# A change to a kernel

A Trainium2 kernel in raw Bass. Each change is traced through the code before it is run; then its result is given, and at the end why.

## The inputs

The reference program's inputs, by name, type and shape:

~~~text
x: float32 [2, 512, 128]
ctx_1024: float32 [2, 77, 128]
fside_BxSxS2_0: float32 [2, 512, 77]
mask_BxSxS2_ik1: int32 [2, 512, 77]
g_xattn: float32 [1]
g_ffn: float32 [1]
L0_xattn_wq_k: float32 [128, 128]
L0_xattn_wq_b: float32 [128]
L0_xattn_wk_k: float32 [128, 128]
L0_xattn_wk_b: float32 [128]
L0_xattn_wv_k: float32 [128, 128]
L0_xattn_wv_b: float32 [128]
L0_xattn_wo_k: float32 [128, 128]
L0_xattn_wo_b: float32 [128]
L0_ffn_ln_gamma: float32 [128]
L0_ffn_ln_beta: float32 [128]
L0_ffn_router_w: float32 [128, 8]
L0_ffn_gate_up_w: float32 [8, 128, 1024]
L0_ffn_down_w: float32 [8, 512, 128]
L0_ffn_shared_gate_up_w: float32 [128, 256]
L0_ffn_shared_down_w: float32 [128, 128]
~~~

## The kernel

This version passes the check below. Parts that the changes do not touch are left out, as marked.

~~~python
from contextlib import ExitStack
import concourse.bass as bass
from concourse import mybir
ALU = mybir.AluOpType
ACT = mybir.ActivationFunctionType
F32 = mybir.dt.float32
F32R = mybir.dt.float32r
BF16 = mybir.dt.bfloat16
I32 = mybir.dt.int32
U32 = mybir.dt.uint32
AX_X = mybir.AxisListType.X
def gated_block(nc, x, ctx_in, group_prob, mask, g_xattn, g_ffn, wq, bq, wk, bk, wv, bv, wo, bo,
                ln_gamma, ln_beta, router_w, gate_up_w, down_w, sh_gate_up_w, sh_down_w, out):
    P = 128
    B, S, D = x.shape
    S2 = ctx_in.shape[1]
    KP = S2 + S2 % 2
    H, DH = 16, D // 16
    G = 4
    HG = H // G
    TPB = S // P
    NT = B * TPB
    TOK = B * S
    E, F = down_w.shape[0], down_w.shape[1]
    FS = sh_down_w.shape[0]
    FC = F // P
    TOPK = 2
    PAIRS = TOPK * NT
# ... lines 29 to 34 stand in the diff
    gp_tiles = group_prob.rearrange("b (t p) k -> p (b t) k", p=P)
    mask_tiles = mask.rearrange("b (t p) k -> p (b t) k", p=P)
    out_tiles = out.rearrange("b (t p) d -> p (b t) d", p=P)
    normed_dram = nc.dram_tensor("normed_rows", (TOK, D), F32, kind="Internal").ap()
    chosen_dram = nc.dram_tensor("chosen_rows", (TOPK * TOK + SLOT_TILES * P, D), F32, kind="Internal").ap()
# ... lines 40 to 56 stand in the diff
        down_sb = sb("down_sb", [P, E * FC * D])
        shgu_sb = sb("shgu_sb", [P, 2 * FS])
        shdown_sb = sb("shdown_sb", [P, D])
        ident = sb("ident", [P, P])
        ident_r = sb("ident_r", [P, P], F32R)
# ... lines 62 to 108 stand in the diff
        rstd2 = sb("rstd2", [P, NT])
        veps3 = sb("veps3", [P, NT])
# ... lines 111 to 113 left out
        x2T = zT
# ... lines 115 to 124 left out
        wgt_g = sb("wgt_g", [P, TOPK, NT])
# ... lines 126 to 134 left out
        slot_f = sb("slot_f", [P, PAIRS])
        slot_i = sb("slot_i", [P, PAIRS], I32)
        sj_i = sb("sj_i", [P, PAIRS], I32)
# ... lines 138 to 147 stand in the diff
        past = sb("past", [P, JC, E])
        exp_f = sb("exp_f", [P, JC])
# ... lines 150 to 156 stand in the diff
        xgT = sb("xgT", [P, 2, P])
        gate = sb("gate", [P, 2, F])
        silu = sb("silu", [P, 2, F])
# ... lines 160 to 172 stand in the diff
            shg_ps shc_s shsilu_s shh_s shd_ps base_s
            xg_s0 xg_s1 xgT_ps xgT_s gu_ps clip_s silu_s hid_s hT_ps hT_s yy_ps yy_s
# ... lines 175 to 178 left out
        def _(sp):
            sp.dma_start(x_sb[:, 0:TPB, :], x_tiles[:, 0:TPB, :]).then_inc(s["x_in0"], 16)
            sp.dma_start(wq_sb[:], wq).then_inc(s["q_in"], 16)
            sp.dma_start(x_sb[:, TPB:NT, :], x_tiles[:, TPB:NT, :]).then_inc(s["x_in1"], 16)
            sp.dma_start(gp_sb[:], gp_tiles).then_inc(s["gp_in"], 16)
            sp.dma_start(wo_sb[:], wo).then_inc(s["small_in"], 16)
            sp.dma_start(router_sb[:], router_w).then_inc(s["small_in"], 16)
            sp.dma_start(shgu_sb[:], sh_gate_up_w).then_inc(s["sh_in"], 16)
            sp.dma_start(shdown_sb[:], sh_down_w).then_inc(s["sh_in"], 16)
            for e in range(E):
                sp.dma_start(gu_sb[:, e * 2 * F:(e + 1) * 2 * F], gate_up_w[e]).then_inc(s["w_in"], 16)
                sp.dma_start(down_sb[:, e * FC * D:(e + 1) * FC * D].rearrange("p (c d) -> p c d", c=FC),
                             down_w[e].rearrange("(c p) d -> p c d", p=P)).then_inc(s["w_in"], 16)
# ... lines 192 to 198 stand in the diff
            sp.wait_ge(s["out_s"], 16)
        @block.gpsimd
        def _(pool):
            pool.memset(neghalf[:], -0.5).then_inc(s["const"], 1)
            pool.memset(ident[:], 0.0).then_inc(s["const"], 1)
            pool.wait_ge(s["const"], 2)
            pool.affine_select(out=ident[:], in_=ident[:], compare_op=ALU.not_equal, fill=1.0, base=0,
                               pattern=[[-1, P]], channel_multiplier=1).then_inc(s["ident_s"], 1)
            pool.iota(part_i[:], [[0, HG]], base=0, channel_multiplier=1).then_inc(s["iota_s"], 1)
            pool.iota(iota_i[:], [[1, P]], base=0, channel_multiplier=0).then_inc(s["iota_s"], 1)
# ... lines 209 to 216 stand in the diff
            pool.memset(earlier[:], 1.0).then_inc(s["const"], 1)
            pool.memset(upto[:], 1.0).then_inc(s["const"], 1)
            pool.wait_ge(s["const"], 5)
            pool.affine_select(out=earlier[:], in_=earlier[:], compare_op=ALU.is_gt, fill=0.0, base=0,
# ... lines 221 to 226 stand in the diff
                pool.wait_ge(s["exp_s"], t + 1)
                if t >= 2:
                    pool.wait_ge(s["pt_ps"], HG * (t - 1))
                pool.tensor_tensor(prob[:, u], expd[:, u], gp_sb[:, t:t + 1, :].to_broadcast([P, H, S2]),
                                   ALU.mult).then_inc(s["prob_s"], 1)
# ... lines 232 to 236 left out
            pool.wait_ge(s["list_s"], 3)
# ... lines 238 to 254 left out
        def _(act):
            act.dma_start(ctx_sb[:], ctx_in.rearrange("b k d -> k b d")).then_inc(s["ctx_in"], 16)
# ... lines 257 to 280 stand in the diff
                u = t % 2
                act.wait_ge(s["shift_s"], t + 1)
# ... lines 283 to 285 left out
                act.activation(expd[:, u], shifted[:, u], ACT.Exp).then_inc(s["exp_s"], 1)
            def back_tile(t):
                u = t % 2
                for i in range(HG):
                    act.wait_ge(s["pt_ps"], HG * t + i + 1)
                    if i == 0 and t >= 2:
                        act.wait_ge(s["o_ps"], t - 1)
                    evac(probT[0:S2, u, i], bank[4 + i % 2][0:S2, :].rearrange("p (g q) -> p g q", g=G))\
                        .then_inc(s["pt_sb"], 1)
# ... lines 295 to 310 stand in the diff
                act.wait_ge(s["shc_s"], b + 1)
                act.activation(sh_silu[:, b * S:(b + 1) * S], sh_gate[:, b * S:(b + 1) * S], ACT.Silu)\
                    .then_inc(s["shsilu_s"], 1)
            def silu_tile(j, u):
                act.wait_ge(s["clip_s"], j + 1)
# ... lines 316 to 322 stand in the diff
                               ACT.Copy, scale=wslot[:, bass.ds(j, 1)]).then_inc(s["yy_s"], 1)
            act.wait_ge(s["list_s"], 3)
# ... lines 325 to 340 left out
        def _(pe):
            pe.wait_ge(s["ident_s"], 1)
            pe.wait_ge(s["ctx_in"], 16)
            for b in range(B):
                m = pe.transpose(bank[2][:, b * S2:(b + 1) * S2], ctx_sb[:, b, :], ident[0:S2, 0:S2])
# ... lines 346 to 367 stand in the diff
                    pe.wait_ge(s["identr_s"], 1)
# ... lines 369 to 396 stand in the diff
                    if k >= 2:
                        pe.wait_ge(s["pt_sb"], k - 1)
                    for g in range(G):
                        m = pe.transpose(bank[4 + i % 2][0:S2, g * P:(g + 1) * P], prob[:, u, G * g + i, :], ident[:])
# ... lines 401 to 410 stand in the diff
                turn(0)
                turn(1)
                for i in range(HG):
                    m = weigh(i)
                    if i + 2 < HG:
# ... lines 416 to 430 stand in the diff
                if 2 <= t < NT + 2:
# ... lines 432 to 434 left out
            for b in range(B):
                pe.wait_ge(s["z2_s"], TPB * (b + 1))
# ... lines 437 to 439 left out
            for t in range(NT):
                if t % TPB == 0:
                    pe.wait_ge(s["x2_s"], t // TPB + 1)
                m = pe.matmul(bank[2][:, t * E:(t + 1) * E], x2T[:, t * P:(t + 1) * P], router_sb[:],
                              start=True, stop=True)
            m.then_inc(s["log_ps"], 1)
# ... lines 446 to 453 stand in the diff
            for t in range(NT - 1):
                n = NT - 1 - t
                pe.matmul(bank[3][:, (t + 1) * E:NT * E], ones[:], member[:, t:t + 1, :].to_broadcast([P, n, E]),
# ... lines 457 to 459 left out
            m.then_inc(s["rank_ps"], 1)
# ... lines 461 to 469 stand in the diff
                pe.wait_ge(s["shh_s"], b + 1)
                for t in range(TPB):
                    m = pe.matmul(bank[b][:, t * D:(t + 1) * D], sh_hT[:, (b * TPB + t) * P:(b * TPB + t + 1) * P],
                                  shdown_sb[:], start=True, stop=True)
                m.then_inc(s["shd_ps"], 1)
            def rows_tile(j, u, nth):
# ... lines 476 to 478 left out
                pe.transpose(bank[0][:, 0:P], xg[:, u], ident[:]).then_inc(s["xgT_ps"], 1)
            def gate_up_tile(j, u):
                e = pe.value_load(exp_i[0:1, bass.ds(j, 1)], min_val=0, max_val=E - 1)
# ... lines 482 to 490 stand in the diff
                if not isinstance(j, int) or j > 0:
                    pe.wait_ge(s["hT_s"], j)
# ... lines 493 to 495 left out
            def down_tile(j, u):
                e = pe.value_load(exp_i[0:1, bass.ds(j, 1)], min_val=0, max_val=E - 1)
                pe.wait_ge(s["hT_s"], j + 1)
# ... lines 499 to 507 left out
            pe.wait_ge(s["list_s"], 3)
# ... lines 509 to 533 left out
        def _(dve):
            steps = [0]
            def step(ins):
                steps[0] += 1
                ins.then_inc(s["dstep"], 1)
                dve.wait_ge(s["dstep"], steps[0])
            def layer_stats(b, src, st, mv, name_st):
                for t in range(b * TPB, (b + 1) * TPB):
                    dve.bn_stats(st[:, t, :], src[:, t, :]).then_inc(s[name_st], 1)
                for t in range(b * TPB, (b + 1) * TPB):
                    dve.wait_ge(s[name_st], t + 1)
                    dve.bn_aggr(mv[:, t, :], st[:, t, :]).then_inc(s["mv_s"], 1)
            for b in range(B):
                dve.wait_ge(s[f"x_in{b}"], 16)
# ... lines 548 to 555 stand in the diff
            step(dve.tensor_scalar(neg[:], mask_sb[:], -1.0, 1e9, ALU.add, ALU.mult))
            dve.tensor_copy(neg_hi[:, :, 0:S2], neg[:]).then_inc(s["neghi_s"], 1)
            dve.wait_ge(s["neghi_s"], 1)
            dve.tensor_tensor(neg_lo[:, :, 0:S2], neg[:], neg_hi[:, :, 0:S2].bitcast(F32), ALU.subtract)\
                .then_inc(s["neglo_s"], 1)
            dve.wait_ge(s["ident_s"], 1)
            dve.tensor_copy(ident_r[:], ident[:]).then_inc(s["identr_s"], 1)
            dve.wait_ge(s["rstd_s"], 1)
            for t in range(NT):
                dve.tensor_scalar(z_sb[:, t, :], x_sb[:, t, :], meanvar[:, t, 0:1], rstd[:, t:t + 1],
# ... lines 566 to 582 stand in the diff
            for b in range(B):
                for i in range(HG):
                    dve.tensor_tensor(
                        v_pad[:, b, :, i, i, :],
# ... lines 587 to 596 stand in the diff
                dve.tensor_reduce(sums[:, u, :], expd[:, u], AX_X, ALU.add).then_inc(s["sum_s"], 1)
                dve.wait_ge(s["sum_s"], t + 1)
                dve.reciprocal(rsum[:, u, :], sums[:, u, :]).then_inc(s["rsum_s"], 1)
                dve.wait_ge(s["rsum_s"], t + 1)
                if t >= 2:
                    dve.wait_ge(s["r_ps"], t - 1)
                dve.tensor_copy(rsum_wide[:, u], rsum[:, u, :].rearrange("p (h a) -> p h a", a=1)
                                .to_broadcast([P, H, DH])).then_inc(s["rwide_s"], 1)
            def normalise(t):
                u = t % 2
# ... lines 607 to 648 stand in the diff
                dve.bn_aggr(meanvar2[:, t, :], stats2[:, t, :]).then_inc(s["mv2_s"], 1)
            dve.wait_ge(s["mv2_s"], NT)
            dve.tensor_scalar(veps2[:], meanvar2[:, :, 1], EPS, None, ALU.add).then_inc(s["ve2_s"], 1)
# ... lines 652 to 654 left out
            dve.tensor_scalar(veps3[:], rr[:], EPS, None, ALU.add).then_inc(s["ve3_s"], 1)
            dve.wait_ge(s["ve3_s"], 1)
            dve.wait_ge(s["rs3_s"], 1)
            step(dve.tensor_tensor(rr[:], rstd2[:], rstd3[:], ALU.mult))
# ... lines 659 to 667 stand in the diff
            step(dve.tensor_copy(logit[:], bank[2][:, 0:NT * E].rearrange("p (t e) -> p t e", t=NT)))
# ... lines 669 to 673 left out
            dve.tensor_tensor(gap[:], best[:, :, 1], best[:, :, 0], ALU.subtract).then_inc(s["gap_s"], 1)
            step(m)
            step(dve.tensor_copy(choice_f[:], best_i[:, :, 0:TOPK].rearrange("p t k -> p k t")))
            for k in range(TOPK):
                m = dve.tensor_tensor(onehot[:, k], iota_f[:, 0:E].rearrange("p (a e) -> p a e", a=1)
                                      .to_broadcast([P, NT, E]),
                                      choice_f[:, k, :].rearrange("p (t a) -> p t a", a=1).to_broadcast([P, NT, E]),
                                      ALU.is_equal)
            step(m)
# ... lines 683 to 695 stand in the diff
            step(dve.tensor_copy(tiles_f[:], tiles_i[:]))
# ... lines 697 to 709 left out
            step(dve.tensor_copy(slot_i[:], slot_f[:]))
            dve.tensor_scalar(sj_i[:], slot_i[:], 7, None, ALU.logical_shift_right)
# ... lines 712 to 729 stand in the diff
            step(dve.tensor_reduce(exp_f[:], past[:], AX_X, ALU.add))
# ... lines 731 to 744 stand in the diff
                dve.scalar_tensor_tensor(out=base[:, t, :], in0=bank[b][:, (t % TPB) * D:(t % TPB + 1) * D],
                                         scalar=tanh_g[:, 1:2], in1=x1[:, t, :], op0=ALU.mult, op1=ALU.add)\
                    .then_inc(s["base_s"], 1)
            def rows_copy(j, u):
# ... lines 749 to 767 stand in the diff
            hid_tile(0, 0)
# ... lines 769 to 779 left out
            dve.tensor_tensor(sum1[:], base[:], chosen[:, 0], ALU.add).then_inc(s["sum1_s"], 1)
            dve.wait_ge(s["sum1_s"], 1)
            dve.tensor_tensor(result[:], sum1[:], chosen[:, 1], ALU.add).then_inc(s["result_s"], 1)
# ... lines 783 to 786 left out
def kernel(**inputs):
# ... lines 788 to 797 left out
    shape = inputs["x"].shape
# ... lines 799 to 802 left out
~~~

## The check

Each version is built for the chip and then run in the instruction-level simulator with its race detector on. The run must end, and the outputs must be finite and agree with the reference within bounds. A version can fail by a data race, a semaphore race, a deadlock, NaN or inf, wrong values, a read of memory that it has not written, or a refusal by the build. The simulator fills memory that was never written with NaN and refuses most reads of bytes that still belong to an earlier tile.

## Change 1, to the kernel above

~~~diff
--- before.py
+++ after.py
@@ -29,6 +29,7 @@
     SLOT_TILES = TOK * TOPK // P + E - 1
     JC = SLOT_TILES + SLOT_TILES % 2
     EPS = 1e-5
+    SP = 3 * P // G
     QSCALE = float(DH) ** -0.5
     assert D == P and FS == P and H == G * HG and HG * KP <= 512
     x_tiles = x.rearrange("b (t p) d -> p (b t) d", p=P)
@@ -40,17 +41,17 @@
     with ExitStack() as ctx:
         def sb(name, shape, dt=F32):
             return ctx.enter_context(nc.sbuf_tensor(name, shape, dt))
+        attention = ExitStack()
+        def at(name, shape, dt=F32):
+            return attention.enter_context(nc.sbuf_tensor(name, shape, dt))
         def sem(name):
             return ctx.enter_context(nc.semaphore(name))
-        bank = [ctx.enter_context(nc.psum_tensor(f"bank{i}", [P, 512], F32)) for i in range(8)]
+        quad = ctx.enter_context(nc.psum_tensor("banks0to3", [P, 4, 512], F32))
+        bank = [quad[:, i, :] for i in range(4)] + \
+            [ctx.enter_context(nc.psum_tensor(f"bank{i}", [P, 512], F32))[:] for i in range(4, 8)]
         x_sb = sb("x_sb", [P, NT, D])
-        ctx_sb = sb("ctx_sb", [S2, B, D])
-        gp_sb = sb("gp_sb", [P, NT, S2])
-        mask_sb = sb("mask_sb", [P, NT, S2], I32)
-        wq_sb, wk_sb, wv_sb, wo_sb = (sb(n, [P, D]) for n in ("wq_sb", "wk_sb", "wv_sb", "wo_sb"))
-        col_sb = sb("col_sb", [P, 4])
-        bv_sb = sb("bv_sb", [S2, D])
-        bo_sb = sb("bo_sb", [P, D])
+        wo_sb = sb("wo_sb", [P, D])
+        col_sb = sb("col_sb", [P, 2])
         gates_sb = sb("gates_sb", [P, 2])
         router_sb = sb("router_sb", [P, E])
         gu_sb = sb("gu_sb", [P, E * 2 * F])
@@ -62,47 +63,56 @@
         earlier = sb("earlier", [P, P], BF16)
         ones = sb("ones", [P, P], BF16)
         upto = sb("upto", [P, E, E])
-        part_i = sb("part_i", [P, HG], I32)
-        part_b = sb("part_b", [P, HG], I32)
-        part_c = sb("part_c", [P, HG], I32)
-        headsel = sb("headsel", [P, HG])
         iota_i = sb("iota_i", [P, P], I32)
         iota_f = sb("iota_f", [P, P])
-        tok_i = sb("tok_i", [P, PAIRS], I32)
-        tok_f = sb("tok_f", [P, PAIRS])
         row_i = sb("row_i", [P, PAIRS], I32)
         row_f = sb("row_f", [P, PAIRS])
         dump_i = sb("dump_i", [P, JC], I32)
         dump_f = sb("dump_f", [P, JC])
         neghalf = sb("neghalf", [P, NT])
-        stats = sb("stats", [P, NT, 6])
-        meanvar = sb("meanvar", [P, NT, 2])
-        veps = sb("veps", [P, NT])
-        rstd = sb("rstd", [P, NT])
         z_sb = sb("z_sb", [P, NT, D])
         zT = sb("zT", [P, TOK])
-        qT = sb("qT", [P, TOK])
-        bq_scaled = sb("bq_scaled", [P, 1])
-        ctxT = sb("ctxT", [P, B, S2])
-        kT = sb("kT", [P, B, S2])
-        kblock = sb("kblock", [P, B, HG, KP])
-        v_pad = sb("v_pad", [S2, B, G, HG, HG, DH])
-        neg = sb("neg", [P, NT, S2])
-        neg_hi = sb("neg_hi", [P, NT, KP], F32R)
-        neg_lo = sb("neg_lo", [P, NT, KP], F32R)
         tanh_g = sb("tanh_g", [P, 2])
         xb = sb("xb", [P, NT, D])
-        top = sb("top", [P, 2, H])
-        shifted = sb("shifted", [P, 2, H, S2])
-        expd = sb("expd", [P, 2, H, S2])
-        prob = sb("prob", [P, 2, H, S2])
-        probT = sb("probT", [P, 2, HG, G, P])
-        sums = sb("sums", [P, 2, H])
-        rsum = sb("rsum", [P, 2, H])
-        rsum_wide = sb("rsum_wide", [P, 2, H, DH])
-        rsumT = sb("rsumT", [P, 2, P])
-        attT = sb("attT", [P, 2, P])
         x1 = sb("x1", [P, NT, D])
+        ctx_sb = at("ctx_sb", [S2, B, D])
+        gp_sb = at("gp_sb", [P, NT, S2])
+        mask_sb = at("mask_sb", [P, NT, S2], I32)
+        wq_sb, wk_sb, wv_sb = (at(n, [P, D]) for n in ("wq_sb", "wk_sb", "wv_sb"))
+        wq3 = at("wq3", [P, G, 3, P // G])
+        wk3 = at("wk3", [P, G, 3, P // G])
+        bq_sb = at("bq_sb", [SP, G])
+        bk_sb = at("bk_sb", [SP, G])
+        bv_sb = at("bv_sb", [S2, D])
+        bo_sb = at("bo_sb", [P, D])
+        part_i = at("part_i", [SP, HG], I32)
+        part_b = at("part_b", [SP, HG], I32)
+        headsel = at("headsel", [SP, HG])
+        stats = at("stats", [P, NT, 6])
+        meanvar = at("meanvar", [P, NT, 2])
+        veps = at("veps", [P, NT])
+        rstd = at("rstd", [P, NT])
+        q_stack = at("q_stack", [SP, G, TOK], F32R)
+        ctxT = at("ctxT", [P, B, S2])
+        k_full = at("k_full", [SP, G, B, S2])
+        k_hi = at("k_hi", [SP, G, B, S2], F32R)
+        k_stack = at("k_stack", [SP, G, B, HG, KP], F32R)
+        v_pad = at("v_pad", [S2, B, G, HG, HG, DH])
+        neg = at("neg", [P, NT, S2])
+        neg_hi = at("neg_hi", [P, NT, KP], F32R)
+        neg_lo = at("neg_lo", [P, NT, KP], F32R)
+        bo_g = at("bo_g", [P, D])
+        top = at("top", [P, 2, H])
+        shifted = at("shifted", [P, 2, H, S2])
+        expd = at("expd", [P, 2, H, S2])
+        prob = at("prob", [P, 2, H, S2])
+        probT = at("probT", [P, 2, HG, G, P])
+        sums = at("sums", [P, 2, H])
+        rsum = at("rsum", [P, 2, H])
+        rsum_wide = at("rsum_wide", [P, 2, H, DH])
+        rsumT = at("rsumT", [P, 2, P])
+        attT = at("attT", [P, 2, P])
+        attention.close()
         stats2 = sb("stats2", [P, NT, 6])
         meanvar2 = sb("meanvar2", [P, NT, 2])
         veps2 = sb("veps2", [P, NT])
@@ -138,10 +148,15 @@
         sr_i = sb("sr_i", [P, PAIRS], I32)
         sj_f = sb("sj_f", [P, PAIRS])
         sr_f = sb("sr_f", [P, PAIRS])
-        hot_r = probT[:, 0].rearrange("p i g q -> p (i g) q")
+        hot_rt = sb("hot_r", [P, PAIRS, P], F32R)
+        hot_r = hot_rt[:]
         hot_j = sb("hot_j", [P, PAIRS, JC])
-        vals = sb("vals", [P, PAIRS, 3])
-        hot_v = sb("hot_v", [P, PAIRS, 3, JC])
+        w_hi = sb("w_hi", [P, PAIRS], F32R)
+        vals = sb("vals", [P, PAIRS, 4])
+        hot_v = sb("hot_v", [P, PAIRS, 4, JC], F32R)
+        row_l = sb("row_l", [P, JC])
+        row_li = sb("row_li", [P, JC], I32)
+        used = sb("used", [P, JC])
         gidx = sb("gidx", [P, JC], I32)
         sidx = sb("sidx", [P, JC], I32)
         wslot = sb("wslot", [P, JC])
@@ -150,7 +165,7 @@
         exp_c = sb("exp_c", [P, JC])
         exp_i = sb("exp_i", [P, JC], I32)
         sh_gate = sb("sh_gate", [P, TOK])
-        sh_silu = qT
+        sh_silu = sb("sh_silu", [P, TOK])
         sh_hT = sb("sh_hT", [P, TOK])
         base = sb("base", [P, NT, D])
         xg = sb("xg", [P, 2, D])
@@ -160,13 +175,13 @@
         hid = sb("hid", [P, 2, F])
         hidT = sb("hidT", [P, 2, F])
         y_all = sb("y_all", [P, SLOT_TILES, D])
-        chosen = hot_r.rearrange("p (k t) d -> p k t d", k=TOPK)
+        chosen = sb("chosen", [P, TOPK, NT, D])
         sum1 = xb
         result = x_sb
-        names = """x_in0 x_in1 ctx_in kv_in q_in col_in gp_in mask_in small_in sh_in gate_in
+        names = """x_in0 x_in1 ctx_in kv_in q_in col_in bias_in gp_in mask_in small_in sh_in gate_in
             w_in const iota_s headsel_s ident_s identr_s
-            stats_s mv_s veps_s rstd_s z_s zT_ps zT_sb q_ps qT_s bqs_s
-            ctxT_ps ctxT_sb k_ps kT_s kb_s kz_s v_ps vz_s v_s neg_s negz_s neghi_s neglo_s tanh_s xb_s
+            stats_s mv_s veps_s rstd_s z_s zT_ps zT_sb q_ps qhi_s qlo_s
+            ctxT_ps ctxT_sb wq3_s wk3_s k_ps kf_s khi_s klo_s ks_s kz_s v_ps vz_s v_s neg_s negz_s neghi_s neglo_s tanh_s bog_s xb_s hotr_s
             score_s max_s shift_s exp_s prob_s pt_ps pt_sb o_ps r_ps r_sb sum_s rsum_s rwide_s
             att_s y_ps x1_s st2_s mv2_s ve2_s rs2_s ve3_s rs3_s rr_s z2_s z2_out x2_ps x2_s
             log_ps dstep gap_s egap_s member_s rank_ps cnt_ps vals_s list_ps list_s expert_s
@@ -192,7 +207,7 @@
             sp.wait_ge(s["z2_s"], NT)
             sp.dma_start(normed_dram.rearrange("(t p) d -> p t d", p=P), z2[:]).then_inc(s["z2_out"], 16)
             sp.wait_ge(s["scat_s"], 16 * SLOT_TILES)
-            sp.dma_start(chosen, chosen_dram[0:TOPK * TOK, :].rearrange("(k t p) d -> p k t d", k=TOPK, p=P))\
+            sp.dma_start(chosen[:], chosen_dram[0:TOPK * TOK, :].rearrange("(k t p) d -> p k t d", k=TOPK, p=P))\
                 .then_inc(s["chosen_s"], 16)
             sp.wait_ge(s["result_s"], 1)
             sp.dma_start(out_tiles, result[:]).then_inc(s["out_s"], 16)
@@ -209,8 +224,7 @@
             pool.wait_ge(s["veps_s"], 1)
             pool.tensor_tensor(rstd[:], veps[:], neghalf[:], ALU.pow).then_inc(s["rstd_s"], 1)
             pool.memset(v_pad[:], 0.0).then_inc(s["vz_s"], 1)
-            pool.memset(kblock[:], 0.0).then_inc(s["kz_s"], 1)
-            pool.iota(tok_i[:], [[0, TOPK], [P, NT]], base=0, channel_multiplier=1).then_inc(s["iota_s"], 1)
+            pool.memset(k_stack[:, :, :, :, S2:KP].bitcast(F32), 0.0).then_inc(s["kz_s"], 1)
             pool.iota(row_i[:], [[TOK, TOPK], [P, NT]], base=0, channel_multiplier=1).then_inc(s["iota_s"], 1)
             pool.iota(dump_i[:], [[P, JC]], base=TOPK * TOK, channel_multiplier=1).then_inc(s["iota_s"], 1)
             pool.memset(ones[:], 1.0).then_inc(s["const"], 1)
@@ -221,6 +235,11 @@
                                pattern=[[1, P]], channel_multiplier=-1).then_inc(s["const"], 1)
             pool.affine_select(out=upto[:], in_=upto[:], compare_op=ALU.is_ge, fill=0.0, base=0,
                                pattern=[[1, E], [-1, E]], channel_multiplier=0).then_inc(s["const"], 1)
+            pool.wait_ge(s["bog_s"], 1)
+            pool.wait_ge(s["x_in0"], 16)
+            pool.wait_ge(s["x_in1"], 16)
+            pool.tensor_tensor(xb[:], x_sb[:], bo_g[:].rearrange("p (a d) -> p a d", a=1).to_broadcast([P, NT, D]),
+                               ALU.add).then_inc(s["xb_s"], 1)
             pool.wait_ge(s["gp_in"], 16)
             for t in range(NT):
                 u = t % 2
@@ -257,24 +276,37 @@
             act.dma_start(wk_sb[:], wk).then_inc(s["kv_in"], 16)
             act.dma_start(wv_sb[:], wv).then_inc(s["kv_in"], 16)
             act.dma_start(bv_sb[:], bv.rearrange("(a d) -> a d", a=1).to_broadcast([S2, D])).then_inc(s["kv_in"], 16)
-            for n, v in enumerate((bq, bk, ln_gamma, ln_beta)):
-                act.dma_start(col_sb[:, n:n + 1], v.rearrange("(d a) -> d a", a=1)).then_inc(s["col_in"], 16)
+            for dst, v in ((bk_sb, bk), (bq_sb, bq)):
+                for a in range(3):
+                    with nc.allow_non_contiguous_dma(reason="a bias on the partitions of its rows"):
+                        act.dma_start(dst[32 * a:32 * a + 32, :], v.rearrange("(g r) -> r g", g=G))\
+                            .then_inc(s["bias_in"], 16)
             act.dma_start(mask_sb[:], mask_tiles).then_inc(s["mask_in"], 16)
             act.dma_start(gates_sb[:, 0:1], g_xattn.rearrange("(a d) -> a d", a=1).to_broadcast([P, 1])).then_inc(s["gate_in"], 16)
             act.dma_start(gates_sb[:, 1:2], g_ffn.rearrange("(a d) -> a d", a=1).to_broadcast([P, 1])).then_inc(s["gate_in"], 16)
+            for n, v in enumerate((ln_gamma, ln_beta)):
+                act.dma_start(col_sb[:, n:n + 1], v.rearrange("(d a) -> d a", a=1)).then_inc(s["col_in"], 16)
             act.dma_start(bo_sb[:], bo.rearrange("(a d) -> a d", a=1).to_broadcast([P, D])).then_inc(s["gate_in"], 16)
             def evac(dst, src):
                 return act.activation(dst, src, ACT.Copy)
+            def thrice(dst, src):
+                return act.activation(dst[:], src[:].rearrange("p (g a r) -> p g a r", g=G, a=1)
+                                      .to_broadcast([P, G, 3, P // G]), ACT.Copy)
+            act.wait_ge(s["kv_in"], 48)
+            thrice(wk3, wk_sb).then_inc(s["wk3_s"], 1)
             act.wait_ge(s["ctxT_ps"], 1)
             evac(ctxT[:], bank[2][:, 0:B * S2].rearrange("p (b k) -> p b k", b=B)).then_inc(s["ctxT_sb"], 1)
+            act.wait_ge(s["q_in"], 16)
+            thrice(wq3, wq_sb).then_inc(s["wq3_s"], 1)
             for b in range(B):
                 act.wait_ge(s["zT_ps"], b + 1)
-                evac(zT[:, b * S:(b + 1) * S], bank[b][:]).then_inc(s["zT_sb"], 1)
+                evac(zT[:, b * S:(b + 1) * S], bank[4 + b]).then_inc(s["zT_sb"], 1)
                 if b == 0:
-                    act.wait_ge(s["bqs_s"], 1)
-                act.wait_ge(s["q_ps"], b + 1)
-                act.activation(qT[:, b * S:(b + 1) * S], bank[4 + b][:], ACT.Identity, bias=bq_scaled[:, 0:1],
-                               scale=QSCALE).then_inc(s["qT_s"], 1)
+                    act.wait_ge(s["bias_in"], 96)
+                for g in range(G):
+                    act.wait_ge(s["q_ps"], b * G + g + 1)
+                    act.activation(q_stack[:, g, b * S:(b + 1) * S], bank[g][0:SP, :], ACT.Identity,
+                                   bias=bq_sb[:, g:g + 1]).then_inc(s["qhi_s"], 1)
             act.wait_ge(s["gate_in"], 48)
             act.activation(tanh_g[:], gates_sb[:], ACT.Tanh).then_inc(s["tanh_s"], 1)
             def exp_tile(t):
@@ -295,16 +327,16 @@
                 act.wait_ge(s["r_ps"], t + 1)
                 if t >= 2:
                     act.wait_ge(s["att_s"], t - 1)
-                evac(rsumT[:, u], bank[6][:, P:2 * P]).then_inc(s["r_sb"], 1)
-            for t in range(NT + 1):
+                evac(rsumT[:, u], bank[6 + u][:, P:2 * P]).then_inc(s["r_sb"], 1)
+            for t in range(NT + 2):
+                if t >= 2:
+                    back_tile(t - 2)
                 if t < NT:
                     exp_tile(t)
-                if t >= 1:
-                    back_tile(t - 1)
             for b in range(B):
                 act.wait_ge(s["x2_ps"], b + 1)
-                act.activation(x2T[:, b * S:(b + 1) * S], bank[b][:], ACT.Identity, bias=col_sb[:, 3:4],
-                               scale=col_sb[:, 2:3]).then_inc(s["x2_s"], 1)
+                act.activation(x2T[:, b * S:(b + 1) * S], bank[b], ACT.Identity, bias=col_sb[:, 1:2],
+                               scale=col_sb[:, 0:1]).then_inc(s["x2_s"], 1)
             act.wait_ge(s["gap_s"], 1)
             act.activation(egap[:], gap[:], ACT.Exp).then_inc(s["egap_s"], 1)
             for b in range(B):
@@ -316,7 +348,7 @@
                 act.activation(silu[:, u], gate[:, u], ACT.Silu).then_inc(s["silu_s"], 1)
             def hidT_tile(j, u):
                 act.wait_ge(s["hT_ps"], j + 1)
-                evac(hidT[:, u], bank[6][:]).then_inc(s["hT_s"], 1)
+                evac(hidT[:, u], bank[6]).then_inc(s["hT_s"], 1)
             def y_tile(j, u):
                 act.wait_ge(s["yy_ps"], j + 1)
                 act.activation(y_all[:, bass.ds(j, 1), :].rearrange("p a d -> p (a d)"), bank[7][:, 0:D],
@@ -346,22 +378,31 @@
             m.then_inc(s["ctxT_ps"], 1)
             pe.wait_ge(s["ctxT_sb"], 1)
             pe.wait_ge(s["kv_in"], 48)
-            pe.matmul(bank[3][:, 0:B * S2], wk_sb[:], ctxT[:].rearrange("p b k -> p (b k)"), start=True, stop=True)\
-                .then_inc(s["k_ps"], 1)
+            pe.wait_ge(s["wk3_s"], 1)
+            for g in range(G):
+                m = pe.matmul(bank[4 + g // 2][0:SP, (g % 2) * B * S2:(g % 2 + 1) * B * S2],
+                              wk3[:, g].rearrange("p a r -> p (a r)"),
+                              ctxT[:].rearrange("p b k -> p (b k)"), start=True, stop=True)
+            m.then_inc(s["k_ps"], 1)
             for b in range(B):
                 m = pe.matmul(bank[6 + b][0:S2, 0:D], ctxT[:, b, :], wv_sb[:], start=True, stop=True)
             m.then_inc(s["v_ps"], 1)
+            pe.wait_ge(s["kf_s"], 1)
             for b in range(B):
                 pe.wait_ge(s["z_s"], TPB * (b + 1))
                 for t in range(TPB):
-                    m = pe.transpose(bank[b][:, t * P:(t + 1) * P], z_sb[:, b * TPB + t, :], ident[:])
+                    m = pe.transpose(bank[4 + b][:, t * P:(t + 1) * P], z_sb[:, b * TPB + t, :], ident[:])
                 m.then_inc(s["zT_ps"], 1)
+            pe.wait_ge(s["wq3_s"], 1)
             for b in range(B):
                 pe.wait_ge(s["zT_sb"], b + 1)
-                if b == 0:
-                    pe.wait_ge(s["q_in"], 16)
-                pe.matmul(bank[4 + b][:], wq_sb[:], zT[:, b * S:(b + 1) * S], start=True, stop=True)\
-                    .then_inc(s["q_ps"], 1)
+                for g in range(G):
+                    if b > 0:
+                        pe.wait_ge(s["qlo_s"], (b - 1) * G + g + 1)
+                        pe.wait_ge(s["qhi_s"], (b - 1) * G + g + 1)
+                    pe.matmul(bank[g][0:SP, :],
+                              wq3[:, g].rearrange("p a r -> p (a r)"),
+                              zT[:, b * S:(b + 1) * S], start=True, stop=True).then_inc(s["q_ps"], 1)
             def scores(t):
                 b = t // TPB
                 if t == 0:
@@ -369,28 +410,25 @@
                     pe.wait_ge(s["neglo_s"], 1)
                     pe.wait_ge(s["neghi_s"], 1)
                     pe.wait_ge(s["negz_s"], 2)
-                    pe.wait_ge(s["zT_sb"], B)
-                    pe.wait_ge(s["kT_s"], 1)
-                    pe.wait_ge(s["kb_s"], B)
-                if t % TPB == 0:
-                    pe.wait_ge(s["qT_s"], b + 1)
-                if t >= 1:
+                    pe.wait_ge(s["ks_s"], G)
+                    pe.wait_ge(s["kz_s"], 1)
+                    pe.wait_ge(s["qlo_s"], B * G)
+                    pe.wait_ge(s["qhi_s"], B * G)
+                else:
                     pe.wait_ge(s["shift_s"], t)
                 for g in range(G):
                     dst = bank[g][:, 0:HG * KP]
                     for n, part in enumerate((neg_hi, neg_lo)):
                         pe.matmul(dst, ident_r[:], part[:, t:t + 1, :].to_broadcast([P, HG, KP]),
                                   start=(n == 0), stop=False)
-                for g in range(G):
-                    r = slice(32 * g, 32 * g + 32)
-                    m = pe.matmul(bank[g][:, 0:HG * KP], qT[r, t * P:(t + 1) * P],
-                                  kblock[r, b].rearrange("p i k -> p (i k)"), start=False, stop=True)
+                    m = pe.matmul(dst, q_stack[:, g, t * P:(t + 1) * P],
+                                  k_stack[:, g, b].rearrange("p i k -> p (i k)"), start=False, stop=True)
                 m.then_inc(s["score_s"], 1)
             def attend(t):
                 b, u = t // TPB, t % 2
                 pe.wait_ge(s["prob_s"], t + 1)
                 if t == 0:
-                    pe.wait_ge(s["qT_s"], B)
+                    pe.wait_ge(s["zT_sb"], B)
                     pe.wait_ge(s["v_s"], B * HG)
                 def turn(i):
                     k = HG * t + i
@@ -401,10 +439,10 @@
                     m.then_inc(s["pt_ps"], 1)
                 def weigh(i):
                     pe.wait_ge(s["pt_sb"], HG * t + i + 1)
-                    if i == 0 and t >= 1:
-                        pe.wait_ge(s["att_s"], t)
+                    if i == 0 and t >= 2:
+                        pe.wait_ge(s["x1_s"], t - 1)
                     for g in range(G):
-                        m = pe.matmul(bank[6][32 * g:32 * g + 32, 0:P],
+                        m = pe.matmul(bank[6 + u][32 * g:32 * g + 32, 0:P],
                                       v_pad[:, b, g, i].rearrange("p a d -> p (a d)"), probT[0:S2, u, i, g, :],
                                       start=(i == 0), stop=(i == HG - 1))
                     return m
@@ -416,15 +454,13 @@
                         turn(i + 2)
                 m.then_inc(s["o_ps"], 1)
                 pe.wait_ge(s["rwide_s"], t + 1)
-                pe.transpose(bank[6][:, P:2 * P], rsum_wide[:, u].rearrange("p h d -> p (h d)"), ident[:])\
+                pe.transpose(bank[6 + u][:, P:2 * P], rsum_wide[:, u].rearrange("p h d -> p (h d)"), ident[:])\
                     .then_inc(s["r_ps"], 1)
             def project(t):
                 pe.wait_ge(s["att_s"], t + 1)
                 if t == 0:
                     pe.wait_ge(s["small_in"], 32)
-                else:
-                    pe.wait_ge(s["x1_s"], t)
-                pe.matmul(bank[7][:, 0:D], attT[:, t % 2], wo_sb[:], start=True, stop=True).then_inc(s["y_ps"], 1)
+                pe.matmul(bank[6 + t % 2][:, 2 * P:2 * P + D], attT[:, t % 2], wo_sb[:], start=True, stop=True).then_inc(s["y_ps"], 1)
             for t in range(NT + 3):
                 if t < NT:
                     scores(t)
@@ -446,8 +482,8 @@
             pe.wait_ge(s["sh_in"], 32)
             pe.wait_ge(s["x2_s"], B)
             for b in range(B):
-                pe.matmul(bank[b][:], shgu_sb[:, 0:FS], x2T[:, b * S:(b + 1) * S], start=True, stop=True)
-                pe.matmul(bank[4 + b][:], shgu_sb[:, FS:2 * FS], x2T[:, b * S:(b + 1) * S], start=True, stop=True)\
+                pe.matmul(bank[b], shgu_sb[:, 0:FS], x2T[:, b * S:(b + 1) * S], start=True, stop=True)
+                pe.matmul(bank[4 + b], shgu_sb[:, FS:2 * FS], x2T[:, b * S:(b + 1) * S], start=True, stop=True)\
                     .then_inc(s["shg_ps"], 1)
             pe.wait_ge(s["member_s"], 1)
             rank = bank[3][:, 0:NT * E]
@@ -461,9 +497,10 @@
             for t in range(NT):
                 m = pe.matmul(bank[6][:, 0:E], ones[:], member[:, t, :], start=(t == 0), stop=(t == NT - 1))
             m.then_inc(s["cnt_ps"], 1)
+            pe.wait_ge(s["hotr_s"], 1)
             pe.wait_ge(s["vals_s"], 1)
             for n in range(PAIRS):
-                m = pe.matmul(bank[7][:, 0:3 * JC], hot_r[:, n, :], hot_v[:, n].rearrange("p v j -> p (v j)"),
+                m = pe.matmul(bank[7][:, 0:4 * JC], hot_r[:, n, :], hot_v[:, n].rearrange("p v j -> p (v j)"),
                               start=(n == 0), stop=(n == PAIRS - 1))
             m.then_inc(s["list_ps"], 1)
             for b in range(B):
@@ -482,9 +519,9 @@
                 pe.wait_ge(s["xgT_s"], j + 1)
                 if not isinstance(j, int) or j > 1:
                     pe.wait_ge(s["hid_s"], j - 1)
-                pe.matmul(bank[2 + u][:], xgT[:, u], gu_sb[:, bass.ds(e * (2 * F), F)], start=True, stop=True)\
+                pe.matmul(bank[2 + u], xgT[:, u], gu_sb[:, bass.ds(e * (2 * F), F)], start=True, stop=True)\
                     .then_inc(s["gu_ps"], 1)
-                pe.matmul(bank[4 + u][:], xgT[:, u], gu_sb[:, bass.ds(e * (2 * F) + F, F)], start=True, stop=True)\
+                pe.matmul(bank[4 + u], xgT[:, u], gu_sb[:, bass.ds(e * (2 * F) + F, F)], start=True, stop=True)\
                     .then_inc(s["gu_ps"], 1)
             def hidden_tile(j, u):
                 pe.wait_ge(s["hid_s"], j + 1)
@@ -548,8 +585,6 @@
                 layer_stats(b, x_sb, stats, meanvar, "stats_s")
             dve.wait_ge(s["mv_s"], NT)
             dve.tensor_scalar(veps[:], meanvar[:, :, 1], EPS, None, ALU.add).then_inc(s["veps_s"], 1)
-            dve.wait_ge(s["col_in"], 64)
-            dve.tensor_scalar(bq_scaled[:], col_sb[:, 0:1], QSCALE, None, ALU.mult).then_inc(s["bqs_s"], 1)
             dve.memset(neg_hi[:, :, S2:KP].bitcast(F32), 0.0).then_inc(s["negz_s"], 1)
             dve.memset(neg_lo[:, :, S2:KP].bitcast(F32), 0.0).then_inc(s["negz_s"], 1)
             dve.wait_ge(s["mask_in"], 16)
@@ -566,17 +601,27 @@
                                   ALU.subtract, ALU.mult).then_inc(s["z_s"], 1)
             dve.wait_ge(s["iota_s"], 2)
             step(dve.tensor_scalar(part_b[:], part_i[:], 3, HG - 1, ALU.logical_shift_right, ALU.bitwise_and))
-            step(dve.tensor_copy(part_c[:], iota_i[:, 0:HG]))
-            step(dve.tensor_tensor(headsel[:], part_b[:], part_c[:], ALU.is_equal))
+            step(dve.tensor_tensor(headsel[:], part_b[:], iota_i[0:SP, 0:HG], ALU.is_equal))
             dve.wait_ge(s["k_ps"], 1)
-            dve.tensor_scalar(kT[:], bank[3][:, 0:B * S2].rearrange("p (b k) -> p b k", b=B), col_sb[:, 1:2], None,
-                              ALU.add).then_inc(s["kT_s"], 1)
-            dve.wait_ge(s["kT_s"], 1)
-            dve.wait_ge(s["kz_s"], 1)
-            for b in range(B):
-                dve.tensor_tensor(kblock[:, b, :, 0:S2], kT[:, b:b + 1, :].to_broadcast([P, HG, S2]),
-                                  headsel[:].rearrange("p (i a) -> p i a", a=1).to_broadcast([P, HG, S2]),
-                                  ALU.mult).then_inc(s["kb_s"], 1)
+            dve.wait_ge(s["bias_in"], 96)
+            for g in range(G):
+                m = dve.tensor_scalar(k_full[:, g], bank[4 + g // 2][0:SP, (g % 2) * B * S2:(g % 2 + 1) * B * S2]
+                                      .rearrange("p (b k) -> p b k", b=B), bk_sb[:, g:g + 1], QSCALE,
+                                      ALU.add, ALU.mult)
+            m.then_inc(s["kf_s"], 1)
+            dve.wait_ge(s["kf_s"], 1)
+            low = slice(2 * P // G, SP)
+            dve.tensor_copy(k_hi[low], k_full[low]).then_inc(s["khi_s"], 1)
+            dve.wait_ge(s["khi_s"], 1)
+            dve.tensor_tensor(k_full[low], k_full[low], k_hi[low].bitcast(F32), ALU.subtract).then_inc(s["klo_s"], 1)
+            dve.wait_ge(s["klo_s"], 1)
+            for g in range(G):
+                for b in range(B):
+                    m = dve.tensor_tensor(k_stack[:, g, b, :, 0:S2],
+                                          k_full[:, g, b:b + 1, :].to_broadcast([SP, HG, S2]),
+                                          headsel[:].rearrange("p (i a) -> p i a", a=1).to_broadcast([SP, HG, S2]),
+                                          ALU.mult)
+                m.then_inc(s["ks_s"], 1)
             dve.wait_ge(s["v_ps"], 1)
             dve.wait_ge(s["kv_in"], 48)
             dve.wait_ge(s["vz_s"], 1)
@@ -587,10 +632,17 @@
                         bank[6 + b][0:S2, 0:D].rearrange("p (g i d) -> p g i d", g=G, i=HG)[:, :, i, :],
                         bv_sb[:].rearrange("p (g i d) -> p g i d", g=G, i=HG)[:, :, i, :], ALU.add)\
                         .then_inc(s["v_s"], 1)
+            mid = slice(P // G, 2 * P // G)
+            for b in range(B):
+                for g in range(G):
+                    dve.wait_ge(s["qhi_s"], b * G + g + 1)
+                    q_mid = q_stack[mid, g, b * S:(b + 1) * S]
+                    dve.scalar_tensor_tensor(out=q_mid, in0=bank[g][mid, :], scalar=bq_sb[mid, g:g + 1],
+                                             in1=q_mid.bitcast(F32), op0=ALU.add, op1=ALU.subtract)\
+                        .then_inc(s["qlo_s"], 1)
             dve.wait_ge(s["tanh_s"], 1)
-            for t in range(NT):
-                dve.scalar_tensor_tensor(out=xb[:, t, :], in0=bo_sb[:], scalar=tanh_g[:, 0:1], in1=x_sb[:, t, :],
-                                         op0=ALU.mult, op1=ALU.add).then_inc(s["xb_s"], 1)
+            dve.wait_ge(s["gate_in"], 48)
+            dve.tensor_scalar(bo_g[:], bo_sb[:], tanh_g[:, 0:1], None, ALU.mult).then_inc(s["bog_s"], 1)
             def soft_sum(t):
                 u = t % 2
                 dve.wait_ge(s["exp_s"], t + 1)
@@ -607,42 +659,39 @@
                 dve.wait_ge(s["r_sb"], t + 1)
                 if t >= 2:
                     dve.wait_ge(s["y_ps"], t - 1)
-                dve.tensor_tensor(attT[:, u], bank[6][:, 0:P], rsumT[:, u], ALU.mult).then_inc(s["att_s"], 1)
+                dve.tensor_tensor(attT[:, u], bank[6 + u][:, 0:P], rsumT[:, u], ALU.mult).then_inc(s["att_s"], 1)
             def residual(t):
                 dve.wait_ge(s["y_ps"], t + 1)
                 if t == 0:
-                    dve.wait_ge(s["xb_s"], NT)
-                dve.scalar_tensor_tensor(out=x1[:, t, :], in0=bank[7][:, 0:D], scalar=tanh_g[:, 0:1], in1=xb[:, t, :],
+                    dve.wait_ge(s["xb_s"], 1)
+                dve.scalar_tensor_tensor(out=x1[:, t, :], in0=bank[6 + t % 2][:, 2 * P:2 * P + D], scalar=tanh_g[:, 0:1], in1=xb[:, t, :],
                                          op0=ALU.mult, op1=ALU.add).then_inc(s["x1_s"], 1)
             def stats_2(t):
                 dve.wait_ge(s["x1_s"], t + 1)
                 dve.bn_stats(stats2[:, t, :], x1[:, t, :]).then_inc(s["st2_s"], 1)
+            score_view = quad[:, :, 0:HG * KP].rearrange("p g (i k) -> p g i k", i=HG)[:, :, :, 0:S2]
+            def by_group(ap):
+                return ap.rearrange("p (g i) k -> p g i k", g=G)
             for t in range(NT + 4):
-                if t < NT:
-                    u = t % 2
-                    dve.wait_ge(s["score_s"], t + 1)
-                    for g in range(G):
-                        m = dve.tensor_reduce(top[:, u, g * HG:(g + 1) * HG],
-                                              bank[g][:, 0:HG * KP].rearrange("p (i k) -> p i k", i=HG)[:, :, 0:S2],
-                                              AX_X, ALU.max)
-                    m.then_inc(s["max_s"], 1)
-                    dve.wait_ge(s["max_s"], t + 1)
-                    if t >= 2:
-                        dve.wait_ge(s["exp_s"], t - 1)
-                    for g in range(G):
-                        m = dve.tensor_tensor(shifted[:, u, g * HG:(g + 1) * HG, :],
-                                              bank[g][:, 0:HG * KP].rearrange("p (i k) -> p i k", i=HG)[:, :, 0:S2],
-                                              top[:, u, g * HG:(g + 1) * HG].rearrange("p (i a) -> p i a", a=1)
-                                              .to_broadcast([P, HG, S2]), ALU.subtract)
-                    m.then_inc(s["shift_s"], 1)
-                if 1 <= t < NT + 1:
-                    soft_sum(t - 1)
                 if 3 <= t < NT + 3:
                     normalise(t - 3)
                 if t >= 4:
                     residual(t - 4)
                 if t >= 5:
                     stats_2(t - 5)
+                if t < NT:
+                    u = t % 2
+                    dve.wait_ge(s["score_s"], t + 1)
+                    dve.tensor_reduce(top[:, u, :].rearrange("p (g i) -> p g i", g=G), score_view, AX_X, ALU.max)\
+                        .then_inc(s["max_s"], 1)
+                    dve.wait_ge(s["max_s"], t + 1)
+                    if t >= 2:
+                        dve.wait_ge(s["exp_s"], t - 1)
+                    dve.tensor_tensor(by_group(shifted[:, u]), score_view,
+                                      by_group(top[:, u, :].rearrange("p (h a) -> p h a", a=1).to_broadcast([P, H, S2])),
+                                      ALU.subtract).then_inc(s["shift_s"], 1)
+                if 1 <= t < NT + 1:
+                    soft_sum(t - 1)
             stats_2(NT - 1)
             for t in range(NT):
                 dve.wait_ge(s["st2_s"], t + 1)
@@ -659,9 +708,8 @@
             for t in range(NT):
                 dve.tensor_scalar(z2[:, t, :], x1[:, t, :], meanvar2[:, t, 0:1], rr[:, t:t + 1],
                                   ALU.subtract, ALU.mult).then_inc(s["z2_s"], 1)
-            dve.wait_ge(s["iota_s"], 5)
+            dve.wait_ge(s["iota_s"], 4)
             dve.tensor_copy(iota_f[:], iota_i[:])
-            dve.tensor_copy(tok_f[:], tok_i[:])
             dve.tensor_copy(row_f[:], row_i[:])
             step(dve.tensor_copy(dump_f[:], dump_i[:]))
             dve.wait_ge(s["log_ps"], 1)
@@ -683,13 +731,14 @@
             dve.tensor_tensor(member[:], onehot[:, 0], onehot[:, 1], ALU.add).then_inc(s["member_s"], 1)
             for b in range(B):
                 dve.wait_ge(s["shg_ps"], b + 1)
-                dve.tensor_scalar(sh_gate[:, b * S:(b + 1) * S], bank[b][:], -10.0, 10.0, ALU.max, ALU.min)\
+                dve.tensor_scalar(sh_gate[:, b * S:(b + 1) * S], bank[b], -10.0, 10.0, ALU.max, ALU.min)\
                     .then_inc(s["shc_s"], 1)
             dve.wait_ge(s["egap_s"], 1)
             step(dve.tensor_scalar(egap1[:], egap[:], 1.0, None, ALU.add))
             step(dve.reciprocal(wgt[:, 0, :], egap1[:]))
             step(dve.tensor_tensor(wgt[:, 1, :], wgt[:, 0, :], egap[:], ALU.mult))
             step(dve.tensor_scalar(wgt_g[:], wgt[:], tanh_g[:, 1:2], None, ALU.mult))
+            step(dve.tensor_copy(w_hi[:], wgt_g[:].rearrange("p k t -> p (k t)")))
             dve.wait_ge(s["cnt_ps"], 1)
             step(dve.tensor_scalar(cnt_i[:], bank[6][:, 0:E], float(P - 1), None, ALU.add))
             step(dve.tensor_scalar(tiles_i[:], cnt_i[:], 7, None, ALU.logical_shift_right))
@@ -712,18 +761,18 @@
             step(dve.tensor_scalar(sr_i[:], slot_i[:], P - 1, None, ALU.bitwise_and))
             dve.tensor_copy(sj_f[:], sj_i[:])
             step(dve.tensor_copy(sr_f[:], sr_i[:]))
-            dve.tensor_copy(vals[:, :, 0], tok_f[:])
-            dve.tensor_copy(vals[:, :, 2], wgt_g[:].rearrange("p k t -> p (k t)"))
-            step(dve.tensor_tensor(vals[:, :, 1], slot_f[:], row_f[:], ALU.subtract))
-            step(dve.tensor_scalar(vals[:, :, 1], vals[:, :, 1], float(TOPK * TOK), None, ALU.add))
+            dve.tensor_copy(vals[:, :, 0], row_f[:])
+            dve.memset(vals[:, :, 1], 1.0)
+            dve.tensor_copy(vals[:, :, 2], w_hi[:].bitcast(F32))
+            dve.tensor_tensor(vals[:, :, 3], wgt_g[:].rearrange("p k t -> p (k t)"), w_hi[:].bitcast(F32), ALU.subtract)
+            dve.tensor_tensor(hot_r, iota_f[:].rearrange("p (a r) -> p a r", a=1).to_broadcast([P, PAIRS, P]),
+                              sr_f[:].rearrange("p (n a) -> p n a", a=1).to_broadcast([P, PAIRS, P]), ALU.is_equal)\
+                .then_inc(s["hotr_s"], 1)
             step(dve.tensor_tensor(hot_j[:], iota_f[:, 0:JC].rearrange("p (a j) -> p a j", a=1).to_broadcast([P, PAIRS, JC]),
                                    sj_f[:].rearrange("p (n a) -> p n a", a=1).to_broadcast([P, PAIRS, JC]), ALU.is_equal))
-            dve.tensor_tensor(hot_r, iota_f[:].rearrange("p (a r) -> p a r", a=1).to_broadcast([P, PAIRS, P]),
-                              sr_f[:].rearrange("p (n a) -> p n a", a=1).to_broadcast([P, PAIRS, P]), ALU.is_equal)
-            for v in range(3):
-                m = dve.tensor_tensor(hot_v[:, :, v, :], hot_j[:], vals[:, :, v:v + 1].to_broadcast([P, PAIRS, JC]),
-                                      ALU.mult)
-            m.then_inc(s["vals_s"], 1)
+            dve.tensor_tensor(hot_v[:], hot_j[:].rearrange("p n (a j) -> p n a j", a=1).to_broadcast([P, PAIRS, 4, JC]),
+                              vals[:].rearrange("p n (v a) -> p n v a", a=1).to_broadcast([P, PAIRS, 4, JC]), ALU.mult)\
+                .then_inc(s["vals_s"], 1)
             step(dve.tensor_tensor(past[:], tiles_incl[:].rearrange("p (a e) -> p a e", a=1).to_broadcast([P, JC, E]),
                                    iota_f[:, 0:JC].rearrange("p (j a) -> p j a", a=1).to_broadcast([P, JC, E]),
                                    ALU.is_le))
@@ -731,14 +780,18 @@
             step(dve.tensor_scalar(exp_c[:], exp_f[:], float(E - 1), None, ALU.min))
             dve.tensor_copy(exp_i[:], exp_c[:]).then_inc(s["expert_s"], 1)
             dve.wait_ge(s["list_ps"], 1)
-            dve.tensor_copy(gidx[:], bank[7][:, 0:JC]).then_inc(s["list_s"], 1)
-            dve.tensor_tensor(sidx[:], dump_f[:], bank[7][:, JC:2 * JC], ALU.subtract)\
-                .then_inc(s["list_s"], 1)
-            dve.tensor_copy(wslot[:], bank[7][:, 2 * JC:3 * JC]).then_inc(s["list_s"], 1)
+            step(dve.tensor_copy(row_l[:], bank[7][:, 0:JC]))
+            dve.tensor_tensor(used[:], bank[7][:, JC:2 * JC], dump_f[:], ALU.mult)
+            step(dve.tensor_copy(row_li[:], row_l[:]))
+            dve.tensor_scalar(gidx[:], row_li[:], TOK - 1, None, ALU.bitwise_and).then_inc(s["list_s"], 1)
+            step(dve.tensor_tensor(used[:], dump_f[:], used[:], ALU.subtract))
+            dve.tensor_tensor(sidx[:], row_l[:], used[:], ALU.add).then_inc(s["list_s"], 1)
+            step(dve.tensor_copy(wslot[:], bank[7][:, 2 * JC:3 * JC]))
+            dve.tensor_tensor(wslot[:], bank[7][:, 3 * JC:4 * JC], wslot[:], ALU.add).then_inc(s["list_s"], 1)
             for b in range(B):
                 c = slice(b * S, (b + 1) * S)
                 dve.wait_ge(s["shsilu_s"], b + 1)
-                dve.tensor_tensor(sh_hT[:, c], bank[4 + b][:], sh_silu[:, c], ALU.mult).then_inc(s["shh_s"], 1)
+                dve.tensor_tensor(sh_hT[:, c], bank[4 + b], sh_silu[:, c], ALU.mult).then_inc(s["shh_s"], 1)
             for t in range(NT):
                 b = t // TPB
                 dve.wait_ge(s["shd_ps"], b + 1)
@@ -749,19 +802,19 @@
                 dve.wait_ge(s["xgT_ps"], j + 1)
                 if not isinstance(j, int) or j > 1:
                     dve.wait_ge(s["gu_ps"], (j - 1) * 2)
-                dve.tensor_scalar(xgT[:, u], bank[0][:, 0:P], col_sb[:, 2:3], col_sb[:, 3:4], ALU.mult, ALU.add)\
+                dve.tensor_scalar(xgT[:, u], bank[0][:, 0:P], col_sb[:, 0:1], col_sb[:, 1:2], ALU.mult, ALU.add)\
                     .then_inc(s["xgT_s"], 1)
             def clip_tile(j, u):
                 dve.wait_ge(s["gu_ps"], j * 2 + 1)
                 if not isinstance(j, int) or j > 1:
                     dve.wait_ge(s["silu_s"], j - 1)
-                dve.tensor_scalar(gate[:, u], bank[2 + u][:], -10.0, 10.0, ALU.max, ALU.min).then_inc(s["clip_s"], 1)
+                dve.tensor_scalar(gate[:, u], bank[2 + u], -10.0, 10.0, ALU.max, ALU.min).then_inc(s["clip_s"], 1)
             def hid_tile(j, u):
                 dve.wait_ge(s["silu_s"], j + 1)
                 dve.wait_ge(s["gu_ps"], j * 2 + 2)
                 if not isinstance(j, int) or j > 1:
                     dve.wait_ge(s["hT_ps"], j - 1)
-                dve.tensor_tensor(hid[:, u], bank[4 + u][:], silu[:, u], ALU.mult).then_inc(s["hid_s"], 1)
+                dve.tensor_tensor(hid[:, u], bank[4 + u], silu[:, u], ALU.mult).then_inc(s["hid_s"], 1)
             rows_copy(0, 0)
             rows_copy(1, 1)
             clip_tile(0, 0)
~~~

### Trace

1. Hunks in order.
   - `SP = 96` is added.
   - `quad` and `bank` views re-cut PSUM banks 0-3.
   - `at()` allocates attention buffers, which `attention.close()` returns before `stats2`.
   - `col_sb` shrinks from 4 to 2 columns. `bq_sb`, `bk_sb`, `wq3`, `wk3`, `q_stack`, `k_full`, `k_hi` and `k_stack` are new.
   - `hot_r`, `chosen` and `sh_silu` get their own bytes. `vals` and `hot_v` go to 4 columns.
   - Semaphores: `bias_in`, `wq3_s`, `wk3_s`, `kf_s`, `khi_s`, `klo_s`, `ks_s`, `qhi_s`, `qlo_s`, `bog_s`, `hotr_s` arrive; `bqs_s`, `qT_s`, `kT_s`, `kb_s` leave.
   - Pool: one iota fewer, a `k_stack` pad memset, and `xb`.
   - Activation queue: six bias DMAs; gamma and beta DMAs move between the gate and `bo` loads.
   - Activation compute: `thrice`, `q_stack`, `back_tile` before `exp_tile`.
   - PE: K in banks 4-5, zT in 4-5, Q in 0-3, three matmuls per score bank, attention output in bank `6 + u`.
   - DVE: `wait_ge(s["col_in"], 64)` and `bq_scaled` go; K and Q splits, `bo_g`, wide max and shift, a new routing list.

2. Does any buffer after `attention.close()` get written too early? During the attention loop only `stats2` is written, by `stats_2(t - 5)`, after `x1_s`. That follows `y_ps`, which PE issues long after its `ctx_sb` transposes and which also follows the K and V work. The other late buffers printed follow `mv2_s`, hence all eight `x1` tiles, whose chain passes through `prob_s`, `pt_sb`, `r_sb`, `att_s` and `xb_s`. Closed by `dve.wait_ge(s["x1_s"], t + 1)`.

3. K path. PE writes `bank[4 + g // 2][0:SP, ...]`, g=0,1 in bank 4 and g=2,3 in bank 5, at disjoint columns with nothing accumulating. DVE reads after `k_ps` and `bias_in` 96 (six DMAs of 16). PE overwrites banks 4-5 with zT only after `pe.wait_ge(s["kf_s"], 1)`. The `low` slice starts at partition 64 in all its operands, so both SBUF inputs share a quadrant. Pad columns come from Pool under `kz_s`; the rest under `ks_s` 4. PE waits for both.

4. Q path, b=0, g=0. PE increments `q_ps` to 1, Activation writes `q_stack[:, 0, 0:S]` and `qhi_s` becomes 1, then DVE subtracts on partitions 32-63 and `qlo_s` becomes 1. For b=1, g=0 PE waits for `qlo_s` 1 and `qhi_s` 1 before rewriting bank 0; for b=1, g=3 both must be 4. Activation and DVE never read one bank together, since DVE waits on `qhi_s`. The rows multiply as hi·hi, lo·hi and hi·lo, with `QSCALE` now on K. The algebra holds.

5. Scores and wide reads. DVE reads four banks in one instruction; the Trainium skill's advanced-details page says one instruction may read several PSUM banks. The views have three free dimensions. PE's next scores wait on `shift_s`, which follows the reduce and the subtract. At t=0 the waits `qlo_s` and `qhi_s` of 8 clear banks 0-3.

6. Bank `6 + u`. Tile 0: o in columns 0:128, r in 128:256, y in 256:384. Activation reads r after `r_ps`, DVE reads o after `r_sb`, PE writes y after `att_s`, and DVE reads y after `y_ps`. Tile 2 reuses bank 6 after `x1_s` 1, and tile 7 reuses bank 7 after `x1_s` 6. No two engines meet in the bank.

7. Is there a cycle? Attend of tile a needs `residual(a-2)`, at DVE trip a+2, which stands ahead of that trip's score wait. It needs a projection whose `att_s` comes from DVE trip a+1. `normalise(a-1)` at trip a+2 needs `back_tile(a-1)`, which needs attend(a-1) and thus `residual(a-3)` at trip a+1. From one DVE trip through the other engines, every arrow leads back to an earlier DVE trip. The first tile has no `x1_s` wait, and the last trips only drain. Pool's new wait on `bog_s` needs `tanh_s`, after the Q work, none of which needs Pool beyond its earlier instructions.

8. Routing list. `iota_s` now receives four increments, matching `wait_ge(s["iota_s"], 4)`. Row numbers reach 2·TOK-1 and `bank[7][:, JC:2 * JC]` is 0 or 1; a used slot gives `dump - dump + row`, an unused one `dump`. Weights are split into `w_hi` and a remainder and added again. `hot_r` and `hot_v` are waited for by `hotr_s` and `vals_s`. The steps separate each dependent DVE pair.

9. Removed waits. The deleted block holds `dve.wait_ge(s["col_in"], 64)`. Its partner `act.dma_start(col_sb[:, n:n + 1], ...).then_inc(s["col_in"], 16)` stays, with two DMAs for gamma and beta, total 32. Who now waits on `col_in`? No printed line does. The bias loads moved to `bias_in`, whose 96 counts only their own six DMAs.

10. Who reads `col_sb`? Activation does in x2T: `bias=col_sb[:, 1:2], scale=col_sb[:, 0:1]`, behind only `x2_ps`. DVE does in `rows_copy`: `col_sb[:, 0:1], col_sb[:, 1:2]`, behind `xgT_ps`. Earlier the DVE wait reached Activation through DVE's later increments. Can another wait stand in? `act.wait_ge(s["gate_in"], 48)` counts two gate loads and `bo`. The `bo` DMA is issued after the gamma and beta DMAs on the same queue. The DMA page of the Trainium skill says completion is not FIFO per issuing engine: a later DMA's full count says nothing about an earlier one's other engines. So `gate_in` 48 does not cover `col_sb`. `bias_in`, `mask_in` and `ctx_in` count other transfers.

11. Could an omitted line wait on `col_in`? Those lines are not printed. An omitted wait for 64 could never be met at 32, and on the printed lines the only wait was the deleted one. The gamma and beta writes are therefore unordered with their first reader, the x2T activation. In time they would normally land long before, so values would look right; the missing order is what a race detector reports.

12. Weighing. Buffer reuse, banks 4-7, the Q and K splits and the list algebra all close on printed waits. The one open fault is the DMA write of `col_sb` against its reads by Activation and DVE, present on every schedule as a missing order. The forecast is a data race on `col_sb`; the remaining doubt is whether an omitted line supplies the wait or the detector credits queue order.

Verdict before the run: it fails with a data race (chance of passing: 18 in 100).

### Result

The version passed the check.

## Why change 1 passed

A near version was refused by the build:

~~~text
AssertionError: matmul: the stationary operand (lhsT) lowers to [[128, 128], [0, 3], [1, 32]], which must be a [K, M] pattern with exactly one free dimension (got 3 dims including the partition dim); slice or rearrange lhsT so its free dims merge (the compiler back end: "RHS AP can only have one free dimension")
  line 843, in kernel: gated_block(nc, *args)
  line 363, in gated_block: @block.tensor
  line 373, in _: m = pe.matmul(bank[4 + g // 2][0:SP, (g % 2) * B * S2:(g % 2 + 1) * B * S2],
~~~

From that version to this one (the hunks that bear on the fault; one other is left out):

~~~diff
--- before.py
+++ after.py
@@ -80,4 +80,6 @@
         mask_sb = at("mask_sb", [P, NT, S2], I32)
         wq_sb, wk_sb, wv_sb = (at(n, [P, D]) for n in ("wq_sb", "wk_sb", "wv_sb"))
+        wq3 = at("wq3", [P, G, 3, P // G])
+        wk3 = at("wk3", [P, G, 3, P // G])
         bq_sb = at("bq_sb", [SP, G])
         bk_sb = at("bk_sb", [SP, G])
@@ -288,6 +290,13 @@
             def evac(dst, src):
                 return act.activation(dst, src, ACT.Copy)
+            def thrice(dst, src):
+                return act.activation(dst[:], src[:].rearrange("p (g a r) -> p g a r", g=G, a=1)
+                                      .to_broadcast([P, G, 3, P // G]), ACT.Copy)
+            act.wait_ge(s["kv_in"], 48)
+            thrice(wk3, wk_sb).then_inc(s["wk3_s"], 1)
             act.wait_ge(s["ctxT_ps"], 1)
             evac(ctxT[:], bank[2][:, 0:B * S2].rearrange("p (b k) -> p b k", b=B)).then_inc(s["ctxT_sb"], 1)
+            act.wait_ge(s["q_in"], 16)
+            thrice(wq3, wq_sb).then_inc(s["wq3_s"], 1)
             for b in range(B):
                 act.wait_ge(s["zT_ps"], b + 1)
@@ -370,7 +379,8 @@
             pe.wait_ge(s["ctxT_sb"], 1)
             pe.wait_ge(s["kv_in"], 48)
+            pe.wait_ge(s["wk3_s"], 1)
             for g in range(G):
                 m = pe.matmul(bank[4 + g // 2][0:SP, (g % 2) * B * S2:(g % 2 + 1) * B * S2],
-                              wk_sb[:, 32 * g:32 * g + 32].rearrange("p (a r) -> p a r", a=1).to_broadcast([P, 3, 32]),
+                              wk3[:, g].rearrange("p a r -> p (a r)"),
                               ctxT[:].rearrange("p b k -> p (b k)"), start=True, stop=True)
             m.then_inc(s["k_ps"], 1)
@@ -384,5 +394,5 @@
                     m = pe.transpose(bank[4 + b][:, t * P:(t + 1) * P], z_sb[:, b * TPB + t, :], ident[:])
                 m.then_inc(s["zT_ps"], 1)
-            pe.wait_ge(s["q_in"], 16)
+            pe.wait_ge(s["wq3_s"], 1)
             for b in range(B):
                 pe.wait_ge(s["zT_sb"], b + 1)
@@ -392,5 +402,5 @@
                         pe.wait_ge(s["qhi_s"], (b - 1) * G + g + 1)
                     pe.matmul(bank[g][0:SP, :],
-                              wq_sb[:, 32 * g:32 * g + 32].rearrange("p (a r) -> p a r", a=1).to_broadcast([P, 3, 32]),
+                              wq3[:, g].rearrange("p a r -> p (a r)"),
                               zT[:, b * S:(b + 1) * S], start=True, stop=True).then_inc(s["q_ps"], 1)
             def scores(t):
~~~

The new matmuls need each 32-column group of `wk` and `wq` three times across 96 stationary columns. `thrice` writes the copies out into `wk3` and `wq3`, shape `[P, G, 3, P // G]`. Then `wk3[:, g].rearrange("p a r -> p (a r)")` is 96 contiguous elements: one free dimension.

The near version broadcast in the operand, `.to_broadcast([P, 3, 32])`, which lowered to `[[128, 128], [0, 3], [1, 32]]` and was refused at the K matmul. That rule comes from the message. The Q matmul had the same form; its own refusal was not run. The copies are ordered by `wk3_s` and `wq3_s`, each waited for on PE.

The suspected `col_sb` race did not show. Gamma and beta are issued on the Activation queue ahead of the `bo` load, as they were before the change, and both readers' engines pass `gate_in` 48 first. By the Trainium skill's DMA page a semaphore increment lands after every earlier write of its SDMA engine. All three transfers have 128 as slowest dimension, so k is 16: the full count of `bo` likely covers gamma and beta on every engine. That the detector credits exactly this is likely, not stated by the run.

On a chip. No chip run of this version is shown, and a pass in the simulator leaves that open.

The trace in hindsight. Step 10 went wrong: "So `gate_in` 48 does not cover `col_sb`." It took the general warning that completion is not FIFO without working out k. The page's counterexample is a later k = 1 transfer after an earlier k = 16 one. Here `bo_sb` and the `col_sb` columns all span 128 partitions, and gamma and beta stand before `bo` on one queue. With strongly ordered increments the full 48 implies their data. `act.wait_ge(s["gate_in"], 48)` and the new `dve.wait_ge(s["gate_in"], 48)` show that both readers wait. Steps 11 and 12 inherit the error: the order is not missing on every schedule. Step 2 has a harmless slip: `meanvar2` does not follow `mv2_s`, since its own `bn_aggr` raises that semaphore; it follows `stats_2(NT - 1)` on DVE and so all eight `x1` tiles, and the conclusion stands.

Steps 3 and 4 checked banks and semaphores but never asked whether the stationary operands `wk3[:, g]` and `wq3[:, g]` were legal patterns, the place where the near version failed. The printed shapes close it.

To carry over. When a change repeats weight columns in a matmul's stationary operand, check that it lowers to one free dimension. When a DMA wait is dropped, work out k for the later transfer on that queue before calling the earlier one unordered.
